# A change to a kernel

A Trainium2 kernel in raw Bass. Each change is traced through the code before it is run; then its result is given, and at the end why.

## The kernel

This version passes the check below. Parts that the changes do not touch are left out, as marked.

~~~python
from contextlib import ExitStack
import concourse.bass as bass
from concourse import mybir
ALU = mybir.AluOpType
ACT = mybir.ActivationFunctionType
X = mybir.AxisListType.X
F32 = mybir.dt.float32
F16 = mybir.dt.float16
BF16 = mybir.dt.bfloat16
I32 = mybir.dt.int32
P = 128
class Stage:
    def __init__(self, sem, steps):
        self.sem, self.n, self.at = sem, len(steps), {s: i for i, s in enumerate(steps)}
    def after(self, turn, step):
        return turn * self.n + (self.at[step] + 1)
def two_layer_graph_attention(nc, x, adj, pairs, Wq, bq, Wk, bk, W_seq, a1, a2, W_out, b_out, out):
    N, D = x.shape
    E = pairs.shape[0]
    NB = N // P
    KT = D // P
    H0, H1 = 8, 16
    D0, D1 = D // H0, D // H1
    SLOPE, EPS, SELF = 0.2, 1e-5, 1e-7
    TC = E // P
# ... lines 26 to 31 stand in the diff
        def sb(name, shape, dt=F32):
            return ctx.enter_context(nc.sbuf_tensor(name, shape, dt))
        def sem(name):
            return ctx.enter_context(nc.semaphore(name))
        def part(buf, off, shape, dt=F32):
            n = 1
            for s in shape:
                n *= s
            words = n * (2 if dt in (F16, BF16) else 4) // 4
            ap = buf[:, off:off + words]
            if dt != F32:
                ap = ap.bitcast(dt)
            names = " ".join(f"a{i}" for i in range(len(shape)))
            return ap.rearrange(f"p ({names}) -> p {names}", **{f"a{i}": s for i, s in enumerate(shape[:-1])}) \
                if len(shape) > 1 else ap
        adjT = sb("adjT", [P, NB, N], BF16)
        arenaA = sb("arenaA", [P, NB * D])
        arenaB = sb("arenaB", [P, NB * D])
        arenaC = sb("arenaC", [P, NB * D])
        stage = sb("stage", [P, 2 * N])
        ident = sb("ident", [P, P])
        ones = sb("ones", [P, P])
        before = sb("before", [P, P])
        below = sb("below", [P, P])
        iota = sb("iota", [P, N], mybir.dt.int16)
        rowid = sb("rowid", [P, NB])
        rec = sb("rec", [P, T, 16])
        recS = sb("recS", [P, T, 9])
        ohot = sb("ohot", [P, 2, CH, P], F16)
        pr = sb("pr", [P, T, 2], I32)
        prf = sb("prf", [P, T, 2])
# ... lines 63 to 69 stand in the diff
        nvali = sb("nvali", [P, 1], I32)
        cur = sb("cur", [P, 16])
        attv = sb("attv", [P, 3, H0])
        tmp = sb("tmp", [P, 16])
        gate = sb("gate", [P, 4])
        curi = sb("curi", [P, 2], I32)
        cidx = sb("cidx", [P, 1], I32)
        winner = sb("winner", [P, 1])
        bqk = sb("bqk", [1, 2, D])
# ... lines 79 to 81 left out
        deg = sb("deg", [P, 2, NB])
# ... lines 83 to 89 left out
        wv = sb("wv", [P, 4])
        bias = sb("bias", [P, 2])
        stats = sb("stats", [P, NB, 6])
        mv = sb("mv", [P, NB, 2])
        rstd = sb("rstd", [P, 2, NB])
        ps = ctx.enter_context(nc.psum_tensor("ps", [P, 8, 512], F32))
# ... lines 96 to 98 left out
        xso = part(arenaA, 6144, [2, D])
        xsoT = part(arenaA, 7168, [2, KT, P])
        xsplit = part(arenaB, 0, [2, NB, D], F16)
        x_again = part(arenaB, 0, [NB, D])
        Wraw = part(arenaC, 4096, [2, KT, D])
        ax = part(arenaC, 0, [NB, D])
        arow = part(stage, 0, [2, N])
        prod8 = part(stage, 0, [2, H0, P])
        prod = part(stage, 0, [D])
        ksb = part(stage, 2048, [D])
        diag = part(stage, 2560, [10, P])
# ... lines 110 to 115 stand in the diff
        c_row = [sem("c_row0"), sem("c_row1")]
        c_av = sem("c_av")
        masks, cleared, idx_made = sem("masks"), sem("cleared"), sem("idx_made")
        high_done, low_done = sem("high_done"), sem("low_done")
        turned, evac_d, evac_a = sem("turned"), sem("evac_d"), sem("evac_a")
        row_summed, row_diag = sem("row_summed"), sem("row_diag")
        ax_made, ax_saved = sem("ax_made"), sem("ax_saved")
# ... lines 123 to 130 left out
        x_turned, x_evac, seq_made, seq_saved = (sem(n) for n in ("x_turned", "x_evac", "seq_made", "seq_saved"))
        s1_turned, s1_saved, s1_store = sem("s1_turned"), sem("s1_saved"), sem("s1_store")
        g_part, g_turned, g_diag, g_all = sem("g_part"), sem("g_turned"), sem("g_diag"), sem("g_all")
        args_made, exps_made = sem("args_made"), sem("exps_made")
# ... lines 135 to 144 left out
        A_pe = Stage(sem("A_pe"), [f"list{c}" for c in range(NCH)] + ["turn", "qk", "rows"])
        A_act = Stage(sem("A_act"), ["xT0", "xT1", "k"])
        B_dve = Stage(sem("B_dve"), ["cur", "idx", "hot", "mx", "d", "cap", "S", "one", "rec",
# ... lines 148 to 150 left out
        C_dve = Stage(sem("C_dve"), ["cur", "curS", "idx", "hot", "sp", "g", "nb", "w", "wx"]
                      + [f"add{b}" for b in range(NB)] + ["end"])
# ... lines 153 to 157 left out
        O2_dve = Stage(sem("O2_dve"), ["cur", "cidx", "blank", "keep", "rec", "end"])
        owner_zero, owner_clear = sem("owner_zero"), sem("owner_clear")
        B_pool = Stage(sem("B_pool"), ["first"])
        C_pool = Stage(sem("C_pool"), ["first"])
        L_dve = Stage(sem("L_dve"), ["seqh", "Fh"] + [f"{k}{j}" for j in range(NB) for k in ("t1_", "t2_", "p_")]
# ... lines 163 to 168 stand in the diff
                with eng.Fori(1, T) as u:
                    with eng.If(u * P < count):
                        body(u)
        def every_tile(eng, body, count):
# ... lines 173 to 178 stand in the diff
        def bank(n, width=512):
            return ps[:, n, 0:width]
        RB = ps[:, 5:8, :].rearrange("p a b -> p (a b)")[:, 0:10 * P].rearrange("p (r e) -> p r e", r=10)
        NW = 2 * KT
# ... lines 183 to 190 left out
        def group_in(g):
            return bank(g % 4) if g < NW else bank(g % 4).rearrange("p (j i) -> p j i", j=4)
        seq = part(arenaA, 0, [NB, D])
        hid = seq
        x1 = ax
        Wseq = part(stage, 0, [KT, D])
        Wa = part(stage, 2048, [KT, 2, H1])
        xT = part(stage, 2304, [2, KT, P])
        wtmp = part(arenaA, 0, [KT, H1, D1])
        eT = part(arenaB, 0, [2, N])
        p_raw = part(arenaB, 0, [N])
# ... lines 202 to 207 stand in the diff
        rden = sb("rden", [P, 2, 8])
        a12 = sb("a12", [P, 2, D1])
        gm = sb("gm", [P, 3, H1])
        M2 = sb("M2", [P, H1])
        EF = part(arenaB, 3 * N + NB * (D1 + 1), [4, NB, H1])
        z = part(recw, NB * 2 * H1, [2, NB, H1])
        Wo = part(stage, 0, [KT, D])
        hT = part(stage, 2048, [2, KT, P])
        zt = part(arenaB, 0, [2, D])
        ze = part(arenaB, 1024, [2, D])
        zt2 = part(arenaB, 2048, [2, D])
# ... lines 219 to 221 left out
        def _(sp):
# ... lines 223 to 230 left out
            for b in range(NB):
                if b >= 2:
                    sp.wait_ge(turned, NW + KT * (b - 1))
                    sp.wait_ge(row_summed, b - 1)
                    sp.wait_ge(row_diag, b - 1)
                sp.dma_start(arow[:, b % 2, :], adj[b * P:(b + 1) * P, :]).then_inc(c_row[b % 2], 16)
            sp.wait_ge(ax_made, NB)
            sp.dma_start(x_again, x.rearrange("(b p) d -> p b d", p=P)).then_inc(again, 16)
            sp.dma_start(a12[:, 0, :], a1.rearrange("(o d) -> o d", o=1).to_broadcast([P, D1])).then_inc(l1_load, 16)
            sp.dma_start(a12[:, 1, :], a2.rearrange("(o d) -> o d", o=1).to_broadcast([P, D1])).then_inc(l1_load, 16)
            sp.wait_ge(m_made, 1)
            count = how_many(sp)
            with sp.If(P < count):
                sp.wait_ge(owner_zero, 1)
                for b in range(NB):
                    sp.dma_start(owner.rearrange("(b p m) o -> b p (m o)", b=NB, p=P)[b], wide).then_inc(owner_clear, 16)
            sp.dma_start(mtab.rearrange("(b p) h -> p b h", p=P), mrow[:]).then_inc(m_store, 16)
            sp.dma_start(Wseq, W_seq.rearrange("(b p) d -> p b d", p=P)).then_inc(l1_load, 16)
# ... lines 249 to 267 stand in the diff
                sp.dma_start(out[b * P:(b + 1) * P, :], x1[:, b, :]).then_inc(stored, 16)
            sp.wait_ge(stored, 16 * NB)
        @block.gpsimd
        def _(pool):
            g = nc.gpsimd
            g.memset(ident[:], 0.0).then_inc(masks, 1)
            g.memset(ones[:], 1.0).then_inc(masks, 1)
            g.memset(bias[:, 0:1], SELF).then_inc(masks, 1)
            g.memset(bias[:, 1:2], EPS).then_inc(masks, 1)
            g.iota(iota[:], [[1, N]], base=0, channel_multiplier=0).then_inc(masks, 1)
            g.iota(rowid[:], [[P, NB]], base=0, channel_multiplier=1,
# ... lines 279 to 289 left out
            for t in range(T):
                g.indirect_dma_start(out=avals[:, t:t + 1], out_offset=None, in_=adj_flat,
                                     in_offset=bass.IndirectOffsetOnAxis(ap=aidx[:, t:t + 1], axis=0)
# ... lines 293 to 296 left out
            def loop_a(u):
                pool.wait_ge(A_dve.sem, A_dve.after(u, "idx"))
                pass_gate(0, A_pool, "first")
                for w, src in ((0, x), (1, x)):
                    g.indirect_dma_start(out=xso[:, w, :], out_offset=None, in_=src,
                                         in_offset=bass.IndirectOffsetOnAxis(ap=curi[:, w:w + 1], axis=0)
# ... lines 303 to 309 left out
            def loop_get(u):
                pool.wait_ge(O2_dve.sem, O2_dve.after(u, "blank"))
                pass_gate(2, O2_pool, "first")
                g.indirect_dma_start(out=winner[:], out_offset=None, in_=owner,
                                     in_offset=bass.IndirectOffsetOnAxis(ap=cidx[:, 0:1], axis=0),
                                     bounds_check=N * N - 1, oob_is_err=False).then_inc(b_own, 16)
            def loop_b(u):
                pool.wait_ge(B_dve.sem, B_dve.after(u, "idx"))
                pass_gate(2, B_pool, "first")
                g.indirect_dma_start(out=mg[:], out_offset=None, in_=mtab,
                                     in_offset=bass.IndirectOffsetOnAxis(ap=curi[:, 0:1], axis=0)).then_inc(b_m, 16)
            def loop_c(u):
                pool.wait_ge(C_dve.sem, C_dve.after(u, "idx"))
                pass_gate(3, C_pool, "first")
                g.indirect_dma_start(out=xso[:, 1, :], out_offset=None, in_=x,
                                     in_offset=bass.IndirectOffsetOnAxis(ap=curi[:, 1:2], axis=0)
                                     ).then_inc(c_gather, 16)
                g.indirect_dma_start(out=tg[:], out_offset=None, in_=wtab,
                                     in_offset=bass.IndirectOffsetOnAxis(ap=curi[:, 0:1], axis=0)
# ... lines 329 to 331 left out
            with pool.If(P < count):
                pool.wait_ge(owner_clear, 16 * NB)
                every_tile(pool, loop_put, count)
                every_tile(pool, loop_get, count)
            pool.wait_ge(m_store, 16)
# ... lines 337 to 342 stand in the diff
            pe.wait_ge(masks, 10)
            def turn_group(g):
                if g >= 4:
                    pe.wait_ge(evac_a if g % 2 else evac_d, evac_count(g - 4))
                for n in range(4):
                    if g < NW:
                        src = Wraw[:, g // KT, n, (g % KT) * P:(g % KT + 1) * P]
                    else:
                        b, q = divmod(g - NW, KT)
                        src = arow[:, b % 2, (4 * q + n) * P:(4 * q + n + 1) * P]
                    ins = t.transpose(bank(g % 4)[:, n * P:(n + 1) * P], src, ident[:])
                ins.then_inc(turned, 1)
            def multiply(b):
# ... lines 356 to 358 left out
                if b >= 2:
                    pe.wait_ge(ax_saved, b - 1)
                for j in range(NB):
                    for w in range(2):
                        ins = t.matmul(bank(4 + b % 2), adjT[:, j, b * P:(b + 1) * P], xsplit[:, w, j, :],
                                       start=(j == 0 and w == 0), stop=(j == NB - 1 and w == 1))
                ins.then_inc(ax_made, 1)
# ... lines 366 to 369 left out
            for b in range(NB + 1):
                if b < NB:
                    pe.wait_ge(c_row[b % 2], 16 * (b // 2 + 1))
                    for q in range(KT):
# ... lines 374 to 379 stand in the diff
            def loop_a(u):
                D_, M_, S_ = A_dve, A_pe, A_act
                for c in range(NCH):
                    pe.wait_ge(D_.sem, D_.after(u, f"hot{c}"))
                    for tt in range(c * CH, min(T, (c + 1) * CH)):
                        ins = t.matmul(ps[:, 0, 0:2], ohot[:, c % 2, tt - c * CH, :], prh[:, tt, :],
                                       start=(tt == 0), stop=(tt == T - 1))
                    ins.then_inc(M_.sem, 1)
                pe.wait_ge(a_gather, 32 * (u + 1))
                for w in range(2):
                    for k in range(KT):
                        ins = t.transpose(ps[:, 1 + w, k * P:(k + 1) * P], xso[:, w, k * P:(k + 1) * P], ident[:])
                ins.then_inc(M_.sem, 1)
                pe.wait_ge(S_.sem, S_.after(u, "xT1"))
                for w in range(2):
                    for k in range(KT):
                        t.matmul(bank(3 + w), xsoT[:, w, k, :], WT[:, w, k, :], start=(k == 0), stop=False)
                    ins = t.matmul(bank(3 + w), ones[0:1, :], bqk[0:1, w, :], start=False, stop=True)
                ins.then_inc(M_.sem, 1)
                pe.wait_ge(D_.sem, D_.after(u, "diag"))
                flat = diag.rearrange("p r e -> p (r e)")
                for k in range(0, 10 * P, 512):
                    n = min(512, 10 * P - k)
                    ins = t.matmul(ps[:, 5 + k // 512, 0:n], ones[:], flat[:, k:k + n], start=True, stop=True)
                ins.then_inc(M_.sem, 1)
            def loop_b(u):
                pe.wait_ge(B_dve.sem, B_dve.after(u, "rec"))
                for b in range(NB):
                    ins = t.matmul(ps[:, 0, b * 9:(b + 1) * 9], wide[:, b * P:(b + 1) * P], curS[:],
                                   start=True, stop=True)
                ins.then_inc(B_pe.sem, 1)
            def loop_c(u):
                pe.wait_ge(C_dve.sem, C_dve.after(u, "wx"))
                for b in range(NB):
                    if b >= 8:
                        pe.wait_ge(C_dve.sem, C_dve.after(u, f"add{b - 8}"))
# ... lines 416 to 423 left out
            for b in range(NB):
                pe.wait_ge(x1_made, b + 1)
                if b >= 2:
                    pe.wait_ge(x_evac, b - 1)
                for k in range(KT):
                    ins = t.transpose(bank(b % 2)[:, k * P:(k + 1) * P], x1[:, b, k * P:(k + 1) * P], ident[:])
                ins.then_inc(x_turned, 1)
                pe.wait_ge(x_evac, b + 1)
                if b >= 2:
                    pe.wait_ge(seq_saved, 2 * (b - 1))
                for k in range(KT):
                    t.matmul(bank(2 + b % 2), xT[:, b % 2, k, :], Wseq[:, k, :], start=(k == 0), stop=(k == KT - 1))
                for k in range(KT):
                    ins = t.matmul(ps[:, 4 + b % 2, 0:2 * H1], xT[:, b % 2, k, :],
                                   Wa[:, k].rearrange("p s h -> p (s h)"), start=(k == 0), stop=(k == KT - 1))
                ins.then_inc(seq_made, 1)
            pe.wait_ge(g_part, 1)
# ... lines 441 to 464 stand in the diff
                for k in range(KT):
                    ins = t.transpose(bank(b % 2)[:, k * P:(k + 1) * P], hid[:, b, k * P:(k + 1) * P], ident[:])
                ins.then_inc(h_turned, 1)
# ... lines 468 to 471 left out
                for k in range(KT):
                    t.matmul(bank(2 + b % 2), hT[:, b % 2, k, :], Wo[:, k, :], start=(k == 0), stop=False)
                t.matmul(bank(2 + b % 2), ones[0:1, :], bo[0:1, 0, :], start=False, stop=True).then_inc(z_made, 1)
        @block.scalar
        def _(act):
            s = nc.scalar
            act.wait_ge(c_x, 16)
            for b in range(NB):
                s.copy(xsplit[:, 0, b, :], x_in[:, b, :]).then_inc(high_done, 1)
            for g in range(1, NG, 2):
                act.wait_ge(turned, g + 1)
                s.copy(group_out(g), group_in(g)).then_inc(evac_a, 1)
                if g >= NW and (g - NW) % KT == 1:
                    b = (g - NW) // KT
                    if b >= 1:
                        act.wait_ge(row_summed, b)
                    s.activation(ohot[:].rearrange("p a b c -> p (a b c)")[:, 0:N], arow[:, b % 2, :], ACT.Identity,
                                 accum_out=deg[:, 0, b:b + 1]).then_inc(row_summed, 1)
            def loop_a(u):
                act.wait_ge(A_pe.sem, A_pe.after(u, "turn"))
                for w in range(2):
                    s.copy(xsoT[:, w].rearrange("p k e -> p (k e)"), bank(1 + w)).then_inc(A_act.sem, 1)
                act.wait_ge(A_pe.sem, A_pe.after(u, "qk"))
                s.copy(ksb, bank(4)).then_inc(A_act.sem, 1)
            def loop_b(u):
                act.wait_ge(B_dve.sem, B_dve.after(u, "cap"))
                s.activation(attv[:, 1, :], attv[:, 0, :], ACT.Exp).then_inc(B_act.sem, 1)
# ... lines 499 to 502 left out
            s.activation(rt[:, 1], rt[:, 0], ACT.Exp, scale=-1.0).then_inc(e_made, 1)
            s.activation(rt[:, 2], rt[:, 0], ACT.Exp, scale=-1.0, bias=bias[:, 0:1]).then_inc(e_made, 1)
            act.wait_ge(var_made, NB)
            s.activation(rstd[:, 0, :], mv[:, :, 1], ACT.Sqrt, bias=bias[:, 1:2]).then_inc(root_made, 1)
            for b in range(NB):
                act.wait_ge(x_turned, b + 1)
# ... lines 509 to 523 stand in the diff
                    act.wait_ge(z_made, b - 1)
                s.copy(hT[:, b % 2].rearrange("p k e -> p (k e)"), bank(b % 2)).then_inc(h_evac, 1)
                act.wait_ge(z_made, b + 1)
                if b >= 2:
                    act.wait_ge(z_used, b - 1)
                s.activation(zt[:, b % 2, :], bank(2 + b % 2), ACT.Relu, scale=-1.0).then_inc(z_neg, 1)
                act.wait_ge(z_neg, b + 1)
                s.activation(ze[:, b % 2, :], zt[:, b % 2, :], ACT.Exp, scale=-1.0).then_inc(z_exp, 1)
            act.wait_ge(var_made, 2 * NB)
            s.activation(rstd[:, 0, :], mv[:, :, 1], ACT.Sqrt, bias=bias[:, 1:2]).then_inc(root_made, 1)
        @block.vector
        def _(dve):
            v = nc.vector
            links = [0]
            def link(ins):
                links[0] += 1
                ins.then_inc(link_d, 1)
                dve.wait_ge(link_d, links[0])
# ... lines 542 to 547 left out
            link(v.tensor_copy(prf[:], pr[:]))
            link(v.tensor_scalar_add(prh[:], prf[:], 1.0))
            v.scalar_tensor_tensor(aidx[:], prf[:, :, 0], float(N), prf[:, :, 1], ALU.mult, ALU.add).then_inc(idx_made, 1)
            for b in range(NB):
                dve.wait_ge(high_done, b + 1)
                v.tensor_tensor(xsplit[:, 1, b, :], x_in[:, b, :], xsplit[:, 0, b, :], ALU.subtract).then_inc(low_done, 1)
# ... lines 554 to 565 stand in the diff
                                           ALU.mult, ALU.add, deg[:, 1, b:b + 1]).then_inc(row_diag, 1)
# ... lines 567 to 572 stand in the diff
            link(v.tensor_copy(scan[:, 0, :], avals[:]))
            side, d = 0, 1
            while d < T:
                v.tensor_copy(scan[:, 1 - side, 0:d], scan[:, side, 0:d])
                link(v.tensor_tensor(scan[:, 1 - side, d:T], scan[:, side, d:T], scan[:, side, 0:T - d], ALU.add))
                side, d = 1 - side, 2 * d
            v.tensor_copy(nval[:, 0:1], scan[:, side, T - 1:T]).then_inc(tot_made, 1)
            dve.wait_ge(off_made, 1)
            link(v.tensor_copy(nval[:, 1:2], ps[:, 6, 0:1]))
            v.tensor_copy(nvali[:], ps[:, 6, 1:2]).then_inc(nv_made, 1)
# ... lines 583 to 588 left out
            def loop_a(u):
                S = A_dve
                def own(step):
                    dve.wait_ge(S.sem, S.after(u, step))
                for c in range(NCH):
                    n = min(CH, T - c * CH)
                    if c >= 2:
                        dve.wait_ge(A_pe.sem, A_pe.after(u, f"list{c - 2}"))
                    v.tensor_tensor(ohot[:, c % 2, 0:n, :], pos[:, c * CH:c * CH + n].unsqueeze(2).to_broadcast([P, n, P]),
                                    iota[:, 0:P].unsqueeze(1).to_broadcast([P, n, P]), ALU.is_equal).then_inc(S.sem, 1)
# ... lines 599 to 616 left out
                dve.wait_ge(A_pe.sem, A_pe.after(u, "rows"))
# ... lines 618 to 665 left out
                def own(step):
                    dve.wait_ge(S.sem, S.after(u, step))
# ... lines 668 to 682 left out
                def own(step):
                    dve.wait_ge(S.sem, S.after(u, step))
# ... lines 685 to 708 left out
                def own(step):
                    dve.wait_ge(S.sem, S.after(u, step))
# ... lines 711 to 764 left out
            def normalize(done, layer):
# ... lines 766 to 772 left out
                for b in range(NB):
                    v.tensor_scalar(x1[:, b, :], x1[:, b, :], mv[:, b, 0:1], rstd[:, 1, b:b + 1], ALU.subtract,
                                    ALU.mult).then_inc(done, 1)
            def add_elu(b):
                dve.wait_ge(z_exp, b + 1)
                link(v.scalar_tensor_tensor(zt2[:, b % 2, :], bank(2 + b % 2), 0.0, ze[:, b % 2, :], ALU.max, ALU.add))
                v.scalar_tensor_tensor(x1[:, b, :], zt2[:, b % 2, :], -1.0, x1[:, b, :], ALU.add,
                                       ALU.add).then_inc(z_used, 1)
# ... lines 781 to 783 left out
            for k in range(2):
# ... lines 785 to 787 left out
                v.tensor_reduce(Wa[:, :, k, :], wtmp, X, ALU.add).then_inc(wa_made, 1)
                dve.wait_ge(wa_made, k + 1)
            for b in range(NB):
                dve.wait_ge(seq_made, b + 1)
                v.tensor_copy(seq[:, b, :], bank(2 + b % 2)).then_inc(seq_saved, 1)
                v.tensor_copy(s12[:, b].rearrange("p s h -> p (s h)"), ps[:, 4 + b % 2, 0:2 * H1]).then_inc(seq_saved, 1)
            dve.wait_ge(seq_saved, 2 * NB)
            v.tensor_reduce(gm[:, 0, :], s12[:, :, 1, :].rearrange("p b h -> p h b"), X, ALU.max).then_inc(g_part, 1)
            dve.wait_ge(g_turned, 1)
            link(v.tensor_reduce(gm[0:H1, 2, 0:1], ps[0:H1, 6, 0:P], X, ALU.max))
            v.tensor_scalar(gm[0:H1, 1, :], ident[0:H1, 0:H1], gm[0:H1, 2, 0:1], None, ALU.mult).then_inc(g_diag, 1)
# ... lines 799 to 841 stand in the diff
_OUTS = [((2048, 512), 'float32')]
def kernel(**inputs):
    import numpy as _np
    import concourse.bacc as _bacc
# ... lines 846 to 860 left out
~~~

## The check

Each version is built for the chip and then run in the instruction-level simulator with its race detector on. The run must end, and the outputs must be finite and agree with the reference within bounds. A version can fail by a data race, a semaphore race, a deadlock, NaN or inf, wrong values, a read of memory that it has not written, or a refusal by the build. The simulator fills memory that was never written with NaN and refuses most reads of bytes that still belong to an earlier tile.

## Change 1, to the kernel above

~~~diff
--- before.py
+++ after.py
@@ -26,6 +26,7 @@
     TAIL = E - TC * P
     T = TC + 1
     CH = 8
+    KE = 6
     FAR = 5.0e6
     assert N * N < FAR < 2 ** 23
     with ExitStack() as ctx:
@@ -63,7 +64,6 @@
         prh = sb("prh", [P, T, 2], F16)
         aidx = sb("aidx", [P, T], I32)
         avals = sb("avals", [P, T])
-        scan = sb("scan", [P, 2, T])
         pos = sb("pos", [P, T])
         gid = sb("gid", [P, 1])
         nval = sb("nval", [P, 2])
@@ -110,6 +110,7 @@
         owner = nc.dram_tensor("owner", (N * N, 1), F32).ap()
         mtab = nc.dram_tensor("mtab", (N, H0), F32).ap()
         wtab = nc.dram_tensor("wtab", (N, 9), F32).ap()
+        seqtab = nc.dram_tensor("seqtab", (N, D + H1), F32).ap()
         etab = nc.dram_tensor("etab", (2, H1, N), F32).ap()
         adj_flat = adj.rearrange("a (b o) -> (a b) o", o=1)
         c_pr, c_x, c_w, c_b = sem("c_pr"), sem("c_x"), sem("c_w"), sem("c_b")
@@ -163,6 +164,17 @@
                       + ["rd", "hid", "end"])
         L_pe = Stage(sem("L_pe"), [f"j{j}" for j in range(NB)])
         c_eb = sem("c_eb")
+        kmade, k_link, ek_made = sem("kmade"), sem("k_link"), sem("ek_made")
+        cnt_made, cnt_summed, bad_made, bad_summed, flag_made = (
+            sem(n) for n in ("cnt_made", "cnt_summed", "bad_made", "bad_summed", "flag_made"))
+        span_made, keys_spread, edge_link, edges_made = (
+            sem(n) for n in ("span_made", "keys_spread", "edge_link", "edges_made"))
+        tab_store, e_span, e_spread, e_arg, e_exp, e_hot, e_mul, e_agg, e_rec, e_hid, sc_made = (
+            sem(n) for n in ("tab_store", "e_span", "e_spread", "e_arg", "e_exp", "e_hot", "e_mul",
+                             "e_agg", "e_rec", "e_hid", "sc_made"))
+        e_gather = [sem("e_gather0"), sem("e_gather1")]
+        sp_half, sp_arg, pre_sc = sem("sp_half"), sem("sp_arg"), sem("pre_sc")
+        ones_set, hid_done, e_link = sem("ones_set"), sem("hid_done"), sem("e_link")
         def tiles(eng, body, count):
             body(0)
             with eng.If(P < count):
@@ -173,6 +185,9 @@
             with eng.Fori(0, T) as u:
                 with eng.If(u * P < count):
                     body(u)
+        def misfits(eng):
+            eng.wait_ge(flag_made, 1)
+            return eng.value_load(badi[0:1, 0:1], min_val=0, max_val=4 * P)
         def how_many(eng):
             eng.wait_ge(nv_made, 1)
             return eng.value_load(nvali[0:1, 0:1], min_val=0, max_val=T * P)
@@ -202,6 +217,26 @@
         p_buf = part(arenaB, N, [2, N])
         seqh = part(arenaB, 3 * N, [NB, D1 + 1])
         eB = part(stage, 0, [2, N])
+        erow = sb("erow", [P, NB * KE])
+        eidx = sb("eidx", [P, NB * KE], I32)
+        eend = sb("eend", [P, 2, NB])
+        bad = sb("bad", [P, 4])
+        badi = sb("badi", [P, 1], I32)
+        key = part(arenaA, 4096, [N])
+        ek = part(arenaA, 6144, [NB, 18])
+        top = part(arenaA, 6144 + 288, [2, 64])
+        scan = part(arenaA, 7680, [2, T])
+        over = part(arenaA, 6144 + 416, [NB])
+        kiota = part(arenaA, 6144 + 432, [16])
+        pick = part(arenaA, 6144 + 448, [2, 4 * KE, 16])
+        spot = part(arenaA, 4096 + 2 * KE * P, [2, 4 * KE])
+        span = part(arenaA, 4096, [2, KE * P])
+        G = part(arenaB, 0, [2, KE, D + H1])
+        ehot = part(stage, 0, [2, KE, P])
+        espan = part(stage, 2 * KE * P, [2, KE * P])
+        earg = part(stage, 4 * KE * P, [3, KE * H1])
+        sden = sb("sden", [P, 2, H1])
+        sc = part(rec[:].rearrange("p t r -> p (t r)"), NB * 2 * H1, [NB, 2, H1])
         recw = rec[:].rearrange("p t r -> p (t r)")
         s12 = part(recw, 0, [NB, 2, H1])
         Fh = sb("Fh", [P, 2, NB])
@@ -249,19 +284,26 @@
             sp.dma_start(bo[:, 0, :], b_out.rearrange("(o d) -> o d", o=1)).then_inc(l1_load, 16)
             sp.wait_ge(w_made, 1)
             sp.dma_start(wtab.rearrange("(b p) h -> p b h", p=P), tab[:]).then_inc(w_store, 16)
-            sp.wait_ge(s1_saved, 2)
-            for k in range(2):
-                sp.dma_start(etab[k], eT[0:H1, k, :]).then_inc(s1_store, 16)
-            sp.wait_ge(s1_store, 32)
-            sp.wait_ge(seq_made, NB)
-            sp.wait_ge(x_evac, NB)
-            sp.dma_start(eB[:, 0, :], etab[0, 0:1, :].to_broadcast([P, N])).then_inc(c_eb, 16)
-            sp.dma_start(eB[:, 1, :], etab[1, 0:1, :].to_broadcast([P, N])).then_inc(c_eb, 16)
-            with sp.Fori(1, H1) as h:
-                sp.wait_ge(L_dve.sem, L_dve.after(h - 1, f"t2_{NB - 1}"))
-                sp.dma_start(eB[:, 0, :], etab[0, bass.ds(h, 1), :].to_broadcast([P, N])).then_inc(c_eb, 16)
-                sp.dma_start(eB[:, 1, :], etab[1, bass.ds(h, 1), :].to_broadcast([P, N])).then_inc(c_eb, 16)
-            sp.wait_ge(L_dve.sem, L_dve.n * H1)
+            for b in range(NB):
+                sp.wait_ge(seq_saved, 2 * (b + 1))
+                sp.dma_start(seqtab[b * P:(b + 1) * P, 0:D], seq[:, b, :]).then_inc(tab_store, 16)
+                sp.dma_start(seqtab[b * P:(b + 1) * P, D:D + H1], s12[:, b, 1, :]).then_inc(tab_store, 16)
+            misfit = misfits(sp)
+            with sp.If(0 < misfit):
+                sp.wait_ge(s1_saved, 2)
+                for k in range(2):
+                    sp.dma_start(etab[k], eT[0:H1, k, :]).then_inc(s1_store, 16)
+                sp.wait_ge(s1_store, 32)
+                sp.wait_ge(seq_made, NB)
+                sp.wait_ge(x_evac, NB)
+                sp.dma_start(eB[:, 0, :], etab[0, 0:1, :].to_broadcast([P, N])).then_inc(c_eb, 16)
+                sp.dma_start(eB[:, 1, :], etab[1, 0:1, :].to_broadcast([P, N])).then_inc(c_eb, 16)
+                with sp.Fori(1, H1) as h:
+                    sp.wait_ge(L_dve.sem, L_dve.after(h - 1, f"t2_{NB - 1}"))
+                    sp.dma_start(eB[:, 0, :], etab[0, bass.ds(h, 1), :].to_broadcast([P, N])).then_inc(c_eb, 16)
+                    sp.dma_start(eB[:, 1, :], etab[1, bass.ds(h, 1), :].to_broadcast([P, N])).then_inc(c_eb, 16)
+            sp.wait_ge(tab_store, 32 * NB)
+            sp.wait_ge(hid_done, 1)
             sp.dma_start(Wo, W_out.rearrange("(b p) d -> p b d", p=P)).then_inc(o_load, 16)
             for b in range(NB):
                 sp.wait_ge(fin, b + 1)
@@ -337,6 +379,18 @@
             tiles(pool, loop_b, count)
             pool.wait_ge(w_store, 16)
             tiles(pool, loop_c, count)
+            misfit = misfits(pool)
+            with pool.If(misfit < 1):
+                pool.wait_ge(edges_made, NB // 4)
+                pool.wait_ge(tab_store, 32 * NB)
+                for b in range(NB):
+                    if b >= 2:
+                        pool.wait_ge(e_agg, b - 1)
+                    for k in range(KE):
+                        g.indirect_dma_start(out=G[:, b % 2, k, :], out_offset=None, in_=seqtab,
+                                             in_offset=bass.IndirectOffsetOnAxis(
+                                                 ap=eidx[:, b * KE + k:b * KE + k + 1], axis=0)
+                                             ).then_inc(e_gather[b % 2], 16)
         @block.tensor
         def _(pe):
             t = nc.tensor
@@ -374,6 +428,22 @@
                         turn_group(NW + KT * b + q)
                 if b >= 1:
                     multiply(b - 1)
+            pe.wait_ge(cnt_made, 1)
+            t.matmul(ps[:, 6, 0:NB], below[:], mv[:, :, 0], start=True, stop=True)
+            t.matmul(ps[:, 6, NB:2 * NB], ones[:], mv[:, :, 0], start=True, stop=True).then_inc(cnt_summed, 1)
+            pe.wait_ge(bad_made, 1)
+            t.matmul(ps[:, 6, 64:65], ones[:], bad[:, 3:4], start=True, stop=True).then_inc(bad_summed, 1)
+            for b in range(NB):
+                pe.wait_ge(span_made, b + 1)
+                if b % 4 == 0 and b >= 8:
+                    pe.wait_ge(edges_made, b // 4 - 1)
+                if b == 0:
+                    pe.wait_ge(ax_saved, NB)
+                for k in range(KE):
+                    o_ = (b % 4 * KE + k) * 18
+                    ins = t.matmul(ps[:, 4 + b // 4 % 2, o_:o_ + 18], span[:, b % 2, k * P:(k + 1) * P], ek[:, b, :],
+                                   start=True, stop=True)
+                ins.then_inc(keys_spread, 1)
             pe.wait_ge(tot_made, 1)
             t.matmul(ps[:, 6, 0:1], below[:], nval[:, 0:1], start=True, stop=True)
             t.matmul(ps[:, 6, 1:2], ones[:], nval[:, 0:1], start=True, stop=True).then_inc(off_made, 1)
@@ -441,24 +511,49 @@
             t.transpose(ps[0:H1, 6, 0:P], gm[:, 0, :], ident[:]).then_inc(g_turned, 1)
             pe.wait_ge(g_diag, 1)
             t.matmul(ps[:, 7, 0:H1], ones[0:H1, :], gm[0:H1, 1, :], start=True, stop=True).then_inc(g_all, 1)
-            pe.wait_ge(exps_made, 2)
-            for k in range(2):
-                if k:
-                    pe.wait_ge(s1_saved, 1)
-                for b in range(NB):
-                    ins = t.transpose(ps[0:H1, b // 4, (b % 4) * P:(b % 4 + 1) * P], EF[:, k, b, :], ident[:])
-                ins.then_inc(s1_turned, 1)
-            pe.wait_ge(s1_saved, 2)
-            with pe.Fori(0, H1) as h:
-                for j in range(NB):
-                    pe.wait_ge(L_dve.sem, L_dve.after(h, f"p_{j}"))
+            def spread(b):
+                pe.wait_ge(e_span, b + 1)
+                for k in range(KE):
+                    ins = t.matmul(ps[:, b % 2, k * 2 * H1:(k + 1) * 2 * H1], espan[:, b % 2, k * P:(k + 1) * P],
+                                   sc[:, b].rearrange("p s h -> p (s h)"), start=True, stop=True)
+                ins.then_inc(e_spread, 1)
+            def pe_dense():
+                pe.wait_ge(exps_made, 2)
+                for k in range(2):
+                    if k:
+                        pe.wait_ge(s1_saved, 1)
                     for b in range(NB):
-                        ins = t.matmul(ps[:, b // 8, (b % 8) * (D1 + 1):(b % 8 + 1) * (D1 + 1)],
-                                       p_buf[:, j % 2, b * P:(b + 1) * P], seqh[:, j, :],
-                                       start=(j == 0 and b % 8 == 0), stop=(j == NB - 1), skip_group_check=True)
-                    ins.then_inc(L_pe.sem, 1)
+                        ins = t.transpose(ps[0:H1, b // 4, (b % 4) * P:(b % 4 + 1) * P], EF[:, k, b, :], ident[:])
+                    ins.then_inc(s1_turned, 1)
+                pe.wait_ge(s1_saved, 2)
+                with pe.Fori(0, H1) as h:
+                    for j in range(NB):
+                        pe.wait_ge(L_dve.sem, L_dve.after(h, f"p_{j}"))
+                        for b in range(NB):
+                            ins = t.matmul(ps[:, b // 8, (b % 8) * (D1 + 1):(b % 8 + 1) * (D1 + 1)],
+                                           p_buf[:, j % 2, b * P:(b + 1) * P], seqh[:, j, :],
+                                           start=(j == 0 and b % 8 == 0), stop=(j == NB - 1), skip_group_check=True)
+                        ins.then_inc(L_pe.sem, 1)
+            misfit = misfits(pe)
+            with pe.If(misfit < 1):
+                pe.wait_ge(sc_made, 1)
+                spread(0)
+                for b in range(NB):
+                    if b + 1 < NB:
+                        spread(b + 1)
+                    if b >= 2:
+                        pe.wait_ge(e_hid, b - 1)
+                    for k in range(KE):
+                        pe.wait_ge(e_mul, b * KE + k + 1)
+                        t.matmul(bank(2 + b % 2), ehot[:, b % 2, k, :], G[:, b % 2, k, 0:D],
+                                 start=(k == 0), stop=(k == KE - 1))
+                        ins = t.matmul(ps[:, 4 + b % 2, 0:H1], ehot[:, b % 2, k, :], G[:, b % 2, k, D:D + H1],
+                                       start=(k == 0), stop=(k == KE - 1))
+                    ins.then_inc(e_agg, 1)
+            with pe.If(0 < misfit):
+                pe_dense()
             pe.wait_ge(o_load, 16)
-            pe.wait_ge(L_dve.sem, L_dve.n * H1)
+            pe.wait_ge(hid_done, 1)
             for b in range(NB):
                 if b >= 2:
                     pe.wait_ge(h_evac, b - 1)
@@ -509,15 +604,22 @@
                 if b >= 2:
                     act.wait_ge(seq_made, b - 1)
                 s.copy(xT[:, b % 2].rearrange("p k e -> p (k e)"), bank(b % 2)).then_inc(x_evac, 1)
-            act.wait_ge(args_made, 1)
-            for k in range(2):
-                s.activation(EF[:, k], z[:, k], ACT.Exp).then_inc(exps_made, 1)
-            act.wait_ge(args_made, 2)
-            s.activation(EF[:, 2], z[:, 0], ACT.Exp).then_inc(exps_made, 1)
-            s.activation(EF[:, 3], z[:, 0], ACT.Exp, scale=SLOPE).then_inc(exps_made, 1)
-            for k in range(2):
-                act.wait_ge(s1_turned, k + 1)
-                s.copy(eT[0:H1, k, :], ps[0:H1, 0:4, :].rearrange("p a b -> p (a b)")).then_inc(s1_saved, 1)
+            misfit = misfits(act)
+            with act.If(misfit < 1):
+                for b in range(NB):
+                    act.wait_ge(e_arg, b + 1)
+                    s.activation(G[:, b % 2, :, D:D + H1], earg[:, 2].rearrange("p (k h) -> p k h", k=KE),
+                                 ACT.Exp).then_inc(e_exp, 1)
+            with act.If(0 < misfit):
+                act.wait_ge(args_made, 1)
+                for k in range(2):
+                    s.activation(EF[:, k], z[:, k], ACT.Exp).then_inc(exps_made, 1)
+                act.wait_ge(args_made, 2)
+                s.activation(EF[:, 2], z[:, 0], ACT.Exp).then_inc(exps_made, 1)
+                s.activation(EF[:, 3], z[:, 0], ACT.Exp, scale=SLOPE).then_inc(exps_made, 1)
+                for k in range(2):
+                    act.wait_ge(s1_turned, k + 1)
+                    s.copy(eT[0:H1, k, :], ps[0:H1, 0:4, :].rearrange("p a b -> p (a b)")).then_inc(s1_saved, 1)
             for b in range(NB):
                 act.wait_ge(h_turned, b + 1)
                 if b >= 2:
@@ -554,12 +656,75 @@
             def save_ax(b):
                 dve.wait_ge(ax_made, b + 1)
                 v.tensor_copy(ax[:, b, :], bank(4 + b % 2)).then_inc(ax_saved, 1)
+            def find_neighbours(b):
+                def chain(ins):
+                    kl[0] += 1
+                    ins.then_inc(k_link, 1)
+                    dve.wait_ge(k_link, kl[0])
+                seg = N // 8
+                chain(v.scalar_tensor_tensor(key, iota[:], 1.0, arow[:, b % 2, :], ALU.add, ALU.mult))
+                for k in range(8):
+                    ins = v.max(top[:, 0, 8 * k:8 * k + 8], key[:, k * seg:(k + 1) * seg])
+                chain(ins)
+                v.tensor_reduce(over[:, b:b + 1], top[:, 0].rearrange("p (s k) -> p s k", k=8)[:, :, 7], X, ALU.max)
+                chain(v.max(ek[:, b, 0:8], top[:, 0]))
+                chain(v.match_replace(top[:, 1], ek[:, b, 0:8], top[:, 0], 0.0))
+                chain(v.max(ek[:, b, 8:16], top[:, 1]))
+            def list_edges():
+                def chain(ins):
+                    kl[0] += 1
+                    ins.then_inc(k_link, 1)
+                    dve.wait_ge(k_link, kl[0])
+                dve.wait_ge(row_summed, NB)
+                v.tensor_scalar_add(kiota, iota[:, 0:16], 0.0)
+                chain(v.tensor_scalar_add(ek[:, :, 17], rowid[:, 0:1].to_broadcast([P, NB]), 1.0))
+                v.tensor_copy(mv[:, :, 0], deg[:, 0, :]).then_inc(cnt_made, 1)
+                dve.wait_ge(cnt_summed, 1)
+                v.tensor_copy(ek[:, :, 16], ps[:, 6, 0:NB])
+                v.tensor_copy(eend[:, 0, :], ps[:, 6, 0:NB])
+                v.tensor_reduce(bad[:, 0:1], over, X, ALU.max)
+                v.tensor_reduce(bad[:, 1:2], deg[:, 0, :], X, ALU.max)
+                chain(v.tensor_reduce(bad[:, 2:3], ps[:, 6, NB:2 * NB], X, ALU.max))
+                v.tensor_tensor(eend[:, 1, :], eend[:, 0, :], deg[:, 0, :], ALU.add)
+                v.tensor_scalar(bad[:, 0:1], bad[:, 0:1], 0.0, None, ALU.is_gt)
+                v.tensor_scalar(bad[:, 1:2], bad[:, 1:2], 16.0, None, ALU.is_gt)
+                chain(v.tensor_scalar(bad[:, 2:3], bad[:, 2:3], float(KE * P), None, ALU.is_gt))
+                v.tensor_reduce(bad[:, 3:4], bad[:, 0:3], X, ALU.add).then_inc(bad_made, 1)
+                dve.wait_ge(bad_summed, 1)
+                v.tensor_copy(badi[:], ps[:, 6, 64:65]).then_inc(flag_made, 1)
+                for b in range(NB):
+                    if b >= 2:
+                        dve.wait_ge(keys_spread, b - 1)
+                    chain(v.tensor_scalar(span[:, b % 2], iota[:, 0:KE * P], eend[:, 1, b:b + 1], None, ALU.is_lt))
+                    v.scalar_tensor_tensor(span[:, b % 2], iota[:, 0:KE * P], eend[:, 0, b:b + 1], span[:, b % 2],
+                                           ALU.is_ge, ALU.mult).then_inc(span_made, 1)
+                    dve.wait_ge(span_made, b + 1)
+                    if b % 4 < 3:
+                        continue
+                    c = b // 4
+                    dve.wait_ge(keys_spread, b + 1)
+                    sp_ = ps[:, 4 + c % 2, 0:4 * KE * 18].rearrange("p (a k) -> p a k", k=18)
+                    chain(v.tensor_copy(pick[:, 1], sp_[:, :, 0:16]))
+                    for q in range(4):
+                        ins = v.tensor_tensor(spot[:, 0, q * KE:(q + 1) * KE], rowid[:, 0:KE],
+                                              sp_[:, q * KE:(q + 1) * KE, 16], ALU.subtract)
+                    chain(ins)
+                    chain(v.tensor_tensor(pick[:, 0], kiota.unsqueeze(1).to_broadcast([P, 4 * KE, 16]),
+                                          spot[:, 0].unsqueeze(2).to_broadcast([P, 4 * KE, 16]), ALU.is_equal))
+                    chain(v.tensor_tensor(pick[:, 0], pick[:, 0], pick[:, 1], ALU.mult))
+                    chain(v.tensor_reduce(spot[:, 1], pick[:, 0], X, ALU.add))
+                    chain(v.tensor_scalar(eidx[:, c * 4 * KE:(c + 1) * 4 * KE], spot[:, 1], -1.0, 0.0, ALU.add, ALU.max))
+                    chain(v.tensor_scalar_add(erow[:, c * 4 * KE:(c + 1) * 4 * KE], sp_[:, :, 17], -1.0))
+                    v.memset(wv[:, 3:4], 0.0).then_inc(edges_made, 1)
+                    dve.wait_ge(edges_made, c + 1)
+            kl = [0]
             dve.wait_ge(masks, 10)
             for g in range(0, NG, 2):
                 dve.wait_ge(turned, g + 1)
                 v.tensor_copy(group_out(g), group_in(g)).then_inc(evac_d, 1)
                 if g >= NW and (g - NW) % KT == 2:
                     b = (g - NW) // KT
+                    find_neighbours(b)
                     if b >= 1:
                         dve.wait_ge(row_diag, b)
                     v.tensor_tensor_reduce(cand[:].rearrange("p b h -> p (b h)"), arow[:, b % 2, b * P:(b + 1) * P], ident[:], 1.0, 0.0,
@@ -567,6 +732,7 @@
                     if b >= 1:
                         save_ax(b - 1)
             save_ax(NB - 1)
+            list_edges()
             dve.wait_ge(c_av, 16 * T)
             link(v.tensor_tensor(scan[:, 0, :], prf[:, :, 0], prf[:, :, 1], ALU.not_equal))
             link(v.tensor_tensor(avals[:], avals[:], scan[:, 0, :], ALU.mult))
@@ -799,43 +965,107 @@
             dve.wait_ge(g_all, 1)
             link(v.tensor_copy(M2[:], ps[:, 7, 0:H1]))
             mB = M2[:].unsqueeze(1).to_broadcast([P, NB, H1])
-            link(v.tensor_tensor(EF[:, 0], s12[:, :, 0, :], mB, ALU.add))
-            link(v.scalar_tensor_tensor(EF[:, 1], EF[:, 0], SLOPE, EF[:, 0], ALU.mult, ALU.max))
-            link(v.tensor_tensor(z[:, 0], EF[:, 0], EF[:, 1], ALU.subtract))
-            v.scalar_tensor_tensor(z[:, 1], EF[:, 0], SLOPE, EF[:, 1], ALU.mult, ALU.subtract).then_inc(args_made, 1)
-            dve.wait_ge(exps_made, 1)
-            v.tensor_tensor(z[:, 0], s12[:, :, 1, :], mB, ALU.subtract).then_inc(args_made, 1)
-            dve.wait_ge(exps_made, 4)
-            dve.wait_ge(s1_store, 32)
-            link(v.memset(seqh[:, :, D1:D1 + 1], 1.0))
-            with dve.Fori(0, H1) as h:
-                L = L_dve
-                def own(step):
-                    dve.wait_ge(L.sem, L.after(h, step))
-                v.tensor_scalar_mul(seqh[:, :, 0:D1], seq[:, :, bass.ds(h * D1, D1)], 1.0).then_inc(L.sem, 1)
-                v.tensor_scalar_mul(Fh[:].unsqueeze(3), EF[:, 2:4, :, bass.ds(h, 1)], 1.0).then_inc(L.sem, 1)
-                own("Fh")
-                dve.wait_ge(c_eb, 32 * (h + 1))
-                for j in range(NB):
-                    v.tensor_scalar(p_raw, eB[:, 0, :], Fh[:, 0, j:j + 1], None, ALU.mult).then_inc(L.sem, 1)
-                    own(f"t1_{j}")
-                    v.scalar_tensor_tensor(p_raw, eB[:, 1, :], Fh[:, 1, j:j + 1], p_raw, ALU.mult,
-                                           ALU.max).then_inc(L.sem, 1)
-                    own(f"t2_{j}")
-                    if j >= 2:
-                        dve.wait_ge(L_pe.sem, L_pe.after(h, f"j{j - 2}"))
-                    v.tensor_tensor(p_buf[:, j % 2, :], p_raw, adjT[:, j, :], ALU.mult).then_inc(L.sem, 1)
-                    own(f"p_{j}")
-                dve.wait_ge(L_pe.sem, L_pe.after(h, f"j{NB - 1}"))
-                O = ps[:, 0:2, 0:8 * (D1 + 1)].rearrange("p a (b d) -> p a b d", b=8)
-                v.reciprocal(rden[:].unsqueeze(3), O[:, :, :, D1:D1 + 1]).then_inc(L.sem, 1)
-                own("rd")
-                for a in range(2):
-                    ins = v.tensor_tensor(hid[:, 8 * a:8 * a + 8, bass.ds(h * D1, D1)], O[:, a, :, 0:D1],
-                                          rden[:, a, :].unsqueeze(2).to_broadcast([P, 8, D1]), ALU.mult)
-                ins.then_inc(L.sem, 1)
-                own("hid")
-                v.memset(wv[:, 3:4], 0.0).then_inc(L.sem, 1)
+            def tie(ins):
+                ties[0] += 1
+                ins.then_inc(e_link, 1)
+                dve.wait_ge(e_link, ties[0])
+            ties = [0]
+            def make_span(b):
+                if b >= 2:
+                    dve.wait_ge(e_spread, b - 1)
+                v.tensor_scalar(espan[:, b % 2], iota[:, 0:KE * P], eend[:, 1, b:b + 1], None,
+                                ALU.is_lt).then_inc(sp_half, 1)
+                dve.wait_ge(sp_half, b + 1)
+                v.scalar_tensor_tensor(espan[:, b % 2], iota[:, 0:KE * P], eend[:, 0, b:b + 1], espan[:, b % 2],
+                                       ALU.is_ge, ALU.mult).then_inc(e_span, 1)
+            def finish(b):
+                dve.wait_ge(e_agg, b + 1)
+                v.reciprocal(sden[:, b % 2], ps[:, 4 + b % 2, 0:H1]).then_inc(e_rec, 1)
+                dve.wait_ge(e_rec, b + 1)
+                v.tensor_tensor(hid[:, b, :].rearrange("p (h d) -> p h d", h=H1),
+                                bank(2 + b % 2).rearrange("p (h d) -> p h d", h=H1),
+                                sden[:, b % 2].unsqueeze(2).to_broadcast([P, H1, D1]), ALU.mult).then_inc(e_hid, 1)
+            def sparse():
+                v.tensor_copy(sc[:, :, 0, :], s12[:, :, 0, :]).then_inc(pre_sc, 1)
+                v.tensor_tensor(EF[:, 0], s12[:, :, 0, :], mB, ALU.add).then_inc(pre_sc, 1)
+                dve.wait_ge(pre_sc, 2)
+                v.scalar_tensor_tensor(sc[:, :, 1, :], EF[:, 0], SLOPE, EF[:, 0], ALU.mult, ALU.max).then_inc(sc_made, 1)
+                dve.wait_ge(seq_made, NB)
+                make_span(0)
+                dve.wait_ge(tab_store, 32 * NB)
+                for b in range(NB):
+                    if b + 1 < NB:
+                        make_span(b + 1)
+                    dve.wait_ge(e_spread, b + 1)
+                    dve.wait_ge(e_gather[b % 2], 16 * KE * (b // 2 + 1))
+                    rows = ps[:, b % 2, 0:KE * 2 * H1].rearrange("p (k s h) -> p k s h", k=KE, s=2)
+                    a0, a1_, a2_ = (earg[:, n].rearrange("p (k h) -> p k h", k=KE) for n in range(3))
+                    if b >= 1:
+                        dve.wait_ge(e_exp, b)
+                    v.tensor_tensor(a0, rows[:, :, 0, :], G[:, b % 2, :, D:D + H1], ALU.add).then_inc(sp_arg, 1)
+                    dve.wait_ge(sp_arg, 4 * b + 1)
+                    v.scalar_tensor_tensor(a1_, a0, SLOPE, a0, ALU.mult, ALU.max).then_inc(sp_arg, 1)
+                    dve.wait_ge(sp_arg, 4 * b + 2)
+                    v.tensor_tensor(a0, a1_, rows[:, :, 1, :], ALU.subtract).then_inc(sp_arg, 1)
+                    dve.wait_ge(sp_arg, 4 * b + 3)
+                    v.tensor_scalar_min(a2_, a0, 0.0).then_inc(e_arg, 1)
+                    for k in range(KE):
+                        v.tensor_scalar(ehot[:, b % 2, k, :], iota[:, 0:P], erow[:, b * KE + k:b * KE + k + 1], None,
+                                        ALU.is_equal)
+                    dve.wait_ge(e_exp, b + 1)
+                    v.memset(wv[:, 3:4], 0.0).then_inc(sp_arg, 1)
+                    for k in range(KE):
+                        g3 = G[:, b % 2, k, 0:D].rearrange("p (h d) -> p h d", h=H1)
+                        v.tensor_tensor(g3, g3, G[:, b % 2, k, D:D + H1].unsqueeze(2).to_broadcast([P, H1, D1]),
+                                        ALU.mult).then_inc(e_mul, 1)
+                    if b >= 1:
+                        finish(b - 1)
+                finish(NB - 1)
+                dve.wait_ge(e_hid, NB)
+            def dense():
+                tie(v.tensor_tensor(EF[:, 0], s12[:, :, 0, :], mB, ALU.add))
+                tie(v.scalar_tensor_tensor(EF[:, 1], EF[:, 0], SLOPE, EF[:, 0], ALU.mult, ALU.max))
+                tie(v.tensor_tensor(z[:, 0], EF[:, 0], EF[:, 1], ALU.subtract))
+                v.scalar_tensor_tensor(z[:, 1], EF[:, 0], SLOPE, EF[:, 1], ALU.mult, ALU.subtract).then_inc(args_made, 1)
+                dve.wait_ge(exps_made, 1)
+                v.tensor_tensor(z[:, 0], s12[:, :, 1, :], mB, ALU.subtract).then_inc(args_made, 1)
+                dve.wait_ge(exps_made, 4)
+                dve.wait_ge(s1_store, 32)
+                tie(v.memset(seqh[:, :, D1:D1 + 1], 1.0))
+                with dve.Fori(0, H1) as h:
+                    L = L_dve
+                    def own(step):
+                        dve.wait_ge(L.sem, L.after(h, step))
+                    v.tensor_scalar_mul(seqh[:, :, 0:D1], seq[:, :, bass.ds(h * D1, D1)], 1.0).then_inc(L.sem, 1)
+                    v.tensor_scalar_mul(Fh[:].unsqueeze(3), EF[:, 2:4, :, bass.ds(h, 1)], 1.0).then_inc(L.sem, 1)
+                    own("Fh")
+                    dve.wait_ge(c_eb, 32 * (h + 1))
+                    for j in range(NB):
+                        v.tensor_scalar(p_raw, eB[:, 0, :], Fh[:, 0, j:j + 1], None, ALU.mult).then_inc(L.sem, 1)
+                        own(f"t1_{j}")
+                        v.scalar_tensor_tensor(p_raw, eB[:, 1, :], Fh[:, 1, j:j + 1], p_raw, ALU.mult,
+                                               ALU.max).then_inc(L.sem, 1)
+                        own(f"t2_{j}")
+                        if j >= 2:
+                            dve.wait_ge(L_pe.sem, L_pe.after(h, f"j{j - 2}"))
+                        v.tensor_tensor(p_buf[:, j % 2, :], p_raw, adjT[:, j, :], ALU.mult).then_inc(L.sem, 1)
+                        own(f"p_{j}")
+                    dve.wait_ge(L_pe.sem, L_pe.after(h, f"j{NB - 1}"))
+                    O = ps[:, 0:2, 0:8 * (D1 + 1)].rearrange("p a (b d) -> p a b d", b=8)
+                    v.reciprocal(rden[:].unsqueeze(3), O[:, :, :, D1:D1 + 1]).then_inc(L.sem, 1)
+                    own("rd")
+                    for a in range(2):
+                        ins = v.tensor_tensor(hid[:, 8 * a:8 * a + 8, bass.ds(h * D1, D1)], O[:, a, :, 0:D1],
+                                              rden[:, a, :].unsqueeze(2).to_broadcast([P, 8, D1]), ALU.mult)
+                    ins.then_inc(L.sem, 1)
+                    own("hid")
+                    v.memset(wv[:, 3:4], 0.0).then_inc(L.sem, 1)
+            misfit = misfits(dve)
+            with dve.If(misfit < 1):
+                sparse()
+            with dve.If(0 < misfit):
+                dense()
+            v.memset(wv[:, 2:3], 0.0).then_inc(hid_done, 1)
             normalize(fin, 1)
 _INS = ['x', 'adj', 'L0_gnn_rel_pair_index', 'L0_gnn_Wq', 'L0_gnn_bq', 'L0_gnn_Wk', 'L0_gnn_bk', 'L1_gnn_W_seq',
         'L1_gnn_a1', 'L1_gnn_a2', 'L1_gnn_W_out', 'L1_gnn_b_out']
~~~

### Trace

1. The diff in order.
 - `KE = 6`; SBUF `scan` dropped; DRAM `seqtab` (N, 528); 31 new semaphores; `misfits`, which loads `badi`.
 - Views in `arenaA` (`key`, `ek`, `top`, `scan`, `over`, `kiota`, `pick`, `spot`, `span`), `arenaB` (`G`) and `stage` (`ehot`, `espan`, `earg`); `sc` in `rec`; new tensors `erow`, `eidx`, `eend`, `bad`, `badi`, `sden`.
 - SP: stores `seqtab`; dense traffic goes under `If`; `hid_done` replaces the `L_dve` wait.
 - Pool: 6 gathers per block into `G`.
 - PE: count, flag and key matmuls (banks 6, 4, 5); sparse and dense branches.
 - ACT: the same branches.
 - DVE: `find_neighbours`, `list_edges`, `sparse`, `dense`.

2. Sizes, with N=2048, D=512, NB=16, H1=16. In `arenaA`: `key` 4096–6144, `span` 4096–5632, `spot` 5632–5680, `ek` 6144–6432, `top` to 6560, `over` 6560–6576, `kiota` 6576–6592, `pick` 6592–7360. `scan` begins at 7680 and needs 2T ≤ 512. E is not printed, but `rec` at 64 bytes per T, together with the other tensors and beside 176 KiB of `adjT`, three arenas and `stage`, keeps T well below 256; `z` needs T ≥ 64. `G` is 6336 words, below `EF` at 6672. `ehot` 0–1536, `espan` to 3072, `earg` to 3360 fit `stage`. New tensors add 1044 bytes, and 8T bytes go.

3. Does `key` overwrite something live? `x_in` and `WT` are placed in left-out lines. DVE waits `high_done` for each block before its subtraction, so ACT's reads are over, and DVE's own reads are covered by `low_done`, which PE waits for before it raises the `turned` that DVE waits for ahead of the first `key` write. `xso` and `xsoT` at 6144–8192 are filled only after `A_dve` "idx", later on DVE than `list_edges`.

4. Can a row be reloaded under `find_neighbours`? It reads `arow[:, b % 2, :]`, then chains. `row_diag` for b comes later on DVE, and SP waits `row_diag` ≥ b-1 before loading row b, so row b-2 has been consumed. For b=2 the wait is 1, which follows row 0's search.

5. Is the neighbour list exact? `key` is (j+1)·adj. Eight segments of 256 give 64 maxima; `over` keeps each eighth, so a segment with 8 or more hits raises the flag. Two rounds of `max` give 16 keys; degree above 16 or a block total above 768 also flags. The layer-0 count sums `avals` as 0/1, agreeing with a binary adj. The flag sum is at most 384, inside `max_val=4 * P`.

6. Bank 6: PE writes columns 0–32 after `cnt_made`; DVE reads them, chains, then raises `bad_made`; only then does PE write column 64. DVE reads that before `flag_made`. The later matmul waits for `tot_made`, which follows on DVE. No PE write meets a DVE read.

7. Key spread. At b=0 PE waits `ax_saved` 16, freeing banks 4 and 5. Blocks 0–3 use 4·6·18 = 432 columns of bank 4, 4–7 bank 5. At b=3 DVE waits `keys_spread` 4 and reads bank 4; `span_made` 5 comes afterwards. At b=8 PE waits `edges_made` 1, at b=12 it waits 2. `span` slot 0 is rewritten at b=2 after `keys_spread` 1. At b=15 the wait is 16, and DVE has made 16 spans. No cycle.

8. Values there: slot e gets row offset o in column 16 and p+1 in 17. `rowid[:, 0:KE]` is 128k+p, which is e, so `spot` is e−o, 0 to 15 for a real slot, and picks one key. An empty slot has zeros: `eidx` is max(−1,0)=0 and `erow` is −1, so its one-hot column is blank. Indices stay within 0–2047.

9. Are same-engine reads after writes held? The Trainium skill's Vector page warns that DRAIN does not make them safe. Each chain carries an increment and a wait. Unmarked writes such as `over`, `kiota` and column 16 are followed by chained instructions before use. `eend[:, 1, :]` is covered by `chain(... bad[:, 2:3] ...)`.

10. `seqtab`: SP waits `seq_saved` 2(b+1), then issues two DMAs of 16 each, 512 in total. Pool, DVE and SP wait for all 512. The DMA page says only a full count means that data has landed; every waiter uses the full total. `hid` aliases `seq`, but `finish` comes after DVE's `tab_store` wait.

11. Does `stage` still hold `Wseq`, `Wa` or `xT` when `espan` is written? `dve.wait_ge(seq_made, NB)` precedes `make_span(0)`, so PE has read them all. `sc` shares words with `z`, which only `dense` writes.

12. Sparse, b=0: DVE makes spans 0 and 1, PE spreads 0 into bank 0 and 1 into bank 1. DVE waits `e_spread` 1 and `e_gather[0]` 96. `sp_arg` runs 1, 2, 3, and the memset makes 4; at b=1 the wait is 5. ACT exponentiates after `e_arg` 1, DVE multiplies after `e_exp` 1, PE accumulates after `e_mul` 1 to 6.

13. Sparse, b=7: `make_span(8)` needs `e_spread` 7, given at PE b=5. Its spread writes bank 0, read by DVE at b=6; those reads ended at `sp_arg` 27, before `e_span` 9. `ehot` slot 1 was used by block 5; `finish(5)` in DVE b=6 waited `e_agg` 6. PE waits `e_hid` 6 before reusing bank 3 and bank 5. Pool waits `e_agg` 6 before refilling `G` slot 1; the `e_gather[1]` target is 96·4. At b=15 no new span is made; `finish(14)` and `finish(15)` end with `e_hid` 16.

14. Could PE and DVE block each other? PE b needs `e_span` b+2, issued at the start of DVE b; DVE b needs `e_spread` b+1, issued in PE b-1; `finish(b-1)` needs PE b-1. Each points backwards, so the order advances.

15. PSUM and numbers: each new DVE instruction takes at most one PSUM tensor input; outputs are SBUF. The two accumulations use separate banks 2+b%2 and 4+b%2 with `start` only at k=0. The argument is leaky(s1+s2) − leaky(s1+max), capped at 0; empty slots give finite values times zero. The denominator equals the dense one up to rounding and a common factor.

16. Moved dense code: SP, PE, ACT and DVE test the same `misfit`, so all enter one branch. `Wo` and the `hid` transposes wait `hid_done`, raised after `e_hid` 16 or the final `L_dve` step. PE reads of `ehot` and `espan` are over, ACT's read of `earg` too.

17. No printed line fails. The riskiest new access is the reuse of `G` and `ehot` slots, closed by `pool.wait_ge(e_agg, b - 1)` and by `dve.wait_ge(e_agg, b + 1)` in `finish`. What remains open is unprinted placement and total space. The forecast is a pass.

Verdict before the run: it passes the check (chance of passing: 80 in 100).

### Result

The version passed the check.

## Why change 1 passed

A near version failed with a data race:

~~~text
RaceCondition: Single-core race (core 0)
WRITE(stage) without proper synchronization with prior op READ(stage) which is DVE instruction #33, but this WRITE is only synchronized with DVE instructions through #32. The current op is SDMA packets on HWDGE queue of SP (qSPDynamicHW) engines 0,1,2,3,4,5,6,7,8,9,10,11,12,13,14,15 (#9 on engine 0).
[cut]
~~~

From that version to this one:

~~~diff
--- before.py
+++ after.py
@@ -725,9 +725,9 @@
                 if g >= NW and (g - NW) % KT == 2:
                     b = (g - NW) // KT
+                    find_neighbours(b)
                     if b >= 1:
                         dve.wait_ge(row_diag, b)
                     v.tensor_tensor_reduce(cand[:].rearrange("p b h -> p (b h)"), arow[:, b % 2, b * P:(b + 1) * P], ident[:], 1.0, 0.0,
                                            ALU.mult, ALU.add, deg[:, 1, b:b + 1]).then_inc(row_diag, 1)
-                    find_neighbours(b)
                     if b >= 1:
                         save_ax(b - 1)
~~~

The new search reads a staged adjacency row, `chain(v.scalar_tensor_tensor(key, iota[:], 1.0, arow[:, b % 2, :], ALU.add, ALU.mult))`, and `arow` lies in `stage`, which SP refills two blocks later. Before loading row b, SP waits only `turned`, `row_summed` and `sp.wait_ge(row_diag, b - 1)`; on the Vector side the only signal is `row_diag`, incremented by the `tensor_tensor_reduce`.

Here `find_neighbours(b)` stands ahead of that instruction, and its first `chain` makes Vector wait for the read to complete before going on. So `row_diag` for block b cannot rise while row b is still being read.

In the near version the call stood after the increment. The count that frees row b's slot could then rise before the `key` instruction had read it, and SP's DMA could overwrite the slot. The message says this: the WRITE of `stage` on SP's queue is ordered only through DVE instruction #32, while #33 reads `stage`. Likely #32 is the `tensor_tensor_reduce` and #33 the `key` instruction. The rule comes from the message and the code: a semaphore raised by a compute instruction covers that instruction, the compute before it on its engine and what it waited for, not a later reader.

On a chip. No chip run of this version is shown, and a pass in the simulator leaves that open.

The trace in hindsight. The forecast was right. Step 4 decided it: "`row_diag` for b comes later on DVE" is the order that the near version reverses. Recounted: 6·528·2 = 6336 words for `G`, 4·6·18 = 432 columns, `sp_arg` 27 at the end of the bank 0 reads of b=6, 1044 bytes of new tensors. Step 2's bound on T is an estimate from space, and step 3 leans on left-out placements of `x_in` and `WT`; step 17 says that placement stayed open. The pass settles both for the simulator. Step 17 named `G` and `ehot` slot reuse as riskiest; the near run points to the `arow` read of step 4.

To carry over. When a change adds a reader of a buffer that another queue refills, check that the semaphore releasing the buffer is incremented after the new read has completed, not merely by an older reader issued before it.
